# Input-turning and duplication chunks on TensorE rewritten from transposes to 64×64 identity matmuls

A Trainium2 kernel in raw Bass, reviewed for correctness before it was run.

## The reference

~~~python
import numpy as np
import jax
import jax.numpy as jnp
def _softmax(x, axis=-1):
    return jax.nn.softmax(x, axis=axis)
def _gelu(x):
    return jax.nn.gelu(x, approximate=True)
def _silu(x):
    return jax.nn.silu(x)
def _sigmoid(x):
    return jax.nn.sigmoid(x)
def _layernorm(x, axis=-1, eps=1e-05):
    m = jnp.mean(x, axis=axis, keepdims=True)
    v = jnp.var(x, axis=axis, keepdims=True)
    return (x - m) / jnp.sqrt(v + eps)
def _scatter_add(tgt, idx, src, axis=0):
    return tgt.at[idx].add(src)
def _segment_sum(src, seg, n):
    return jax.ops.segment_sum(src, seg, n)
kernel_name = 'mk_conv_preact_d2_conv_nhwc768_r2_3e757d'
def setup_inputs(seed: int=0):
    np.random.seed(seed)
    _w = jnp.asarray
    def _rec_inputs():
        import jax
        import jax.numpy as jnp
        _gk = jax.random.key(seed)
        x = -0.0004039 + 1 * jax.random.normal(jax.random.fold_in(_gk, 1), (4, 32, 32, 384), jnp.float32)
        return x
    x = _rec_inputs()
    def _L0_conv_setup():
        import jax, jax.numpy as jnp
        import numpy as np
        B_, H_, W_, DM = (4, 32, 32, 384)
        DI = int(0.5 * DM)
        N = 16
        R = -(-DM // 16)
        K = 4
        def selective_scan(xs, dts, As, Bs, Cs, Dsk):
            u = jnp.moveaxis(xs, -1, 0)
            d = jnp.moveaxis(dts, -1, 0)
            Bt = jnp.moveaxis(Bs, -1, 0)
            Ct = jnp.moveaxis(Cs, -1, 0)
            def step(h, inp):
                u_t, d_t, B_t, C_t = inp
                dA = jnp.exp(d_t[..., None] * As)
                h = h * dA + (d_t * u_t)[..., None] * B_t[:, :, None, :]
                y = jnp.einsum('bkcn,bkn->bkc', h, C_t)
                return (h, y)
            h0 = jnp.zeros(u.shape[1:] + (As.shape[-1],), u.dtype)
            _, ys = jax.lax.scan(step, h0, (u, d, Bt, Ct))
            ys = jnp.moveaxis(ys, 0, -1)
            return ys + Dsk[None, :, :, None] * xs
        key = jax.random.key(seed)
        ks = jax.random.split(key, 8)
        s = lambda i, shape, sc=0.02: jax.random.normal(ks[i], shape, jnp.float32) * sc
        return dict(x=jax.random.normal(ks[0], (B_, H_, W_, DM), jnp.float32), in_proj_w=s(1, (2 * DI, DM)), conv_w=s(2, (DI, 1, 3, 3)), conv_b=jnp.zeros((DI,), jnp.float32), x_proj_w=s(3, (K, R + 2 * N, DI)), dt_projs_w=s(4, (K, DI, R)), dt_projs_b=s(5, (K, DI)), A_logs=jnp.log(jnp.tile(jnp.arange(1, N + 1, dtype=jnp.float32)[None, :], (K * DI, 1))), Ds=jnp.ones((K * DI,), jnp.float32), out_norm_g=jnp.ones((DI,), jnp.float32), out_norm_b=jnp.zeros((DI,), jnp.float32), out_proj_w=s(6, (DM, DI)))
    _L0_conv_all = _L0_conv_setup()
    _L0_conv_in = {k: v for k, v in _L0_conv_all.items() if k in ('in_proj_w', 'conv_w', 'conv_b', 'x_proj_w', 'dt_projs_w', 'dt_projs_b', 'A_logs', 'Ds', 'out_norm_g', 'out_norm_b', 'out_proj_w')}
    del _L0_conv_all
    def _L1_conv_setup():
        import jax, jax.numpy as jnp
        import numpy as np
        B, H, W, C = (32, 32, 32, 384)
        E = 4
        TOPK = 2
        HD = int(C * 0.25)
        key = jax.random.key(seed)
        ks = jax.random.split(key, 7)
        x = jax.random.normal(ks[0], (B, H, W, C), dtype=jnp.float32)
        router_w = jax.random.normal(ks[1], (E, C), dtype=jnp.float32) * 0.02
        router_b = jnp.zeros((E,), dtype=jnp.float32)
        fc1_w = jax.random.normal(ks[2], (E, HD, C), dtype=jnp.float32) * (1.0 / np.sqrt(C))
        fc1_b = jax.random.normal(ks[3], (E, HD), dtype=jnp.float32) * 0.01
        fc2_w = jax.random.normal(ks[4], (E, C, HD), dtype=jnp.float32) * (1.0 / np.sqrt(HD))
        fc2_b = jax.random.normal(ks[5], (E, C), dtype=jnp.float32) * 0.01
        return {'x': x, 'router_w': router_w, 'router_b': router_b, 'fc1_w': fc1_w, 'fc1_b': fc1_b, 'fc2_w': fc2_w, 'fc2_b': fc2_b}
    _L1_conv_all = _L1_conv_setup()
    _L1_conv_in = {k: v for k, v in _L1_conv_all.items() if k in ('router_w', 'router_b', 'fc1_w', 'fc1_b', 'fc2_w', 'fc2_b')}
    del _L1_conv_all
    return {'x': x, 'L0_conv_in_proj_w': _L0_conv_in['in_proj_w'], 'L0_conv_conv_w': _L0_conv_in['conv_w'], 'L0_conv_conv_b': _L0_conv_in['conv_b'], 'L0_conv_x_proj_w': _L0_conv_in['x_proj_w'], 'L0_conv_dt_projs_w': _L0_conv_in['dt_projs_w'], 'L0_conv_dt_projs_b': _L0_conv_in['dt_projs_b'], 'L0_conv_A_logs': _L0_conv_in['A_logs'], 'L0_conv_Ds': _L0_conv_in['Ds'], 'L0_conv_out_norm_g': _L0_conv_in['out_norm_g'], 'L0_conv_out_norm_b': _L0_conv_in['out_norm_b'], 'L0_conv_out_proj_w': _L0_conv_in['out_proj_w'], 'L1_conv_router_w': _L1_conv_in['router_w'], 'L1_conv_router_b': _L1_conv_in['router_b'], 'L1_conv_fc1_w': _L1_conv_in['fc1_w'], 'L1_conv_fc1_b': _L1_conv_in['fc1_b'], 'L1_conv_fc2_w': _L1_conv_in['fc2_w'], 'L1_conv_fc2_b': _L1_conv_in['fc2_b']}
def reference(x, L0_conv_in_proj_w, L0_conv_conv_w, L0_conv_conv_b, L0_conv_x_proj_w, L0_conv_dt_projs_w, L0_conv_dt_projs_b, L0_conv_A_logs, L0_conv_Ds, L0_conv_out_norm_g, L0_conv_out_norm_b, L0_conv_out_proj_w, L1_conv_router_w, L1_conv_router_b, L1_conv_fc1_w, L1_conv_fc1_b, L1_conv_fc2_w, L1_conv_fc2_b):
    import jax
    import jax.numpy as jnp
    def _L0_conv_ref(x, in_proj_w, conv_w, conv_b, x_proj_w, dt_projs_w, dt_projs_b, A_logs, Ds, out_norm_g, out_norm_b, out_proj_w):
        import jax, jax.numpy as jnp
        import numpy as np
        B_, H_, W_, DM = (4, 32, 32, 384)
        DI = int(0.5 * DM)
        N = 16
        R = -(-DM // 16)
        K = 4
        def selective_scan(xs, dts, As, Bs, Cs, Dsk):
            u = jnp.moveaxis(xs, -1, 0)
            d = jnp.moveaxis(dts, -1, 0)
            Bt = jnp.moveaxis(Bs, -1, 0)
            Ct = jnp.moveaxis(Cs, -1, 0)
            def step(h, inp):
                u_t, d_t, B_t, C_t = inp
                dA = jnp.exp(d_t[..., None] * As)
                h = h * dA + (d_t * u_t)[..., None] * B_t[:, :, None, :]
                y = jnp.einsum('bkcn,bkn->bkc', h, C_t)
                return (h, y)
            h0 = jnp.zeros(u.shape[1:] + (As.shape[-1],), u.dtype)
            _, ys = jax.lax.scan(step, h0, (u, d, Bt, Ct))
            ys = jnp.moveaxis(ys, 0, -1)
            return ys + Dsk[None, :, :, None] * xs
        B, H, W, _ = x.shape
        L = H * W
        xz = x @ in_proj_w.T
        xh, z = jnp.split(xz, 2, axis=-1)
        xc = jnp.transpose(xh, (0, 3, 1, 2))
        xc = jax.lax.conv_general_dilated(xc, conv_w, (1, 1), 'SAME', feature_group_count=DI)
        xc = jax.nn.silu(xc + conv_b[None, :, None, None])
        x_flat = xc.reshape(B, DI, L)
        x_t = jnp.transpose(xc, (0, 1, 3, 2)).reshape(B, DI, L)
        x_hwwh = jnp.stack([x_flat, x_t], 1)
        xs = jnp.concatenate([x_hwwh, jnp.flip(x_hwwh, -1)], 1)
        x_dbl = jnp.einsum('bkdl,kcd->bkcl', xs, x_proj_w)
        dts, Bs, Cs = jnp.split(x_dbl, [R, R + N], axis=2)
        dts = jnp.einsum('bkrl,kdr->bkdl', dts, dt_projs_w)
        dts = jax.nn.softplus(dts + dt_projs_b[None, :, :, None])
        As = -jnp.exp(A_logs).reshape(K, DI, N)
        out_y = selective_scan(xs, dts, As, Bs, Cs, Ds.reshape(K, DI))
        inv_y = jnp.flip(out_y[:, 2:4], -1)
        wh_y = jnp.transpose(out_y[:, 1].reshape(B, DI, W, H), (0, 1, 3, 2)).reshape(B, DI, L)
        invwh_y = jnp.transpose(inv_y[:, 1].reshape(B, DI, W, H), (0, 1, 3, 2)).reshape(B, DI, L)
        y = out_y[:, 0] + inv_y[:, 0] + wh_y + invwh_y
        y = jnp.transpose(y, (0, 2, 1)).reshape(B, H, W, DI)
        mu = y.mean(-1, keepdims=True)
        var = y.var(-1, keepdims=True)
        y = (y - mu) / jnp.sqrt(var + 1e-05) * out_norm_g + out_norm_b
        y = y * jax.nn.silu(z)
        return y @ out_proj_w.T
    def _L1_conv_ref(x, router_w, router_b, fc1_w, fc1_b, fc2_w, fc2_b):
        import jax, jax.numpy as jnp
        import numpy as np
        B, H, W, C = (32, 32, 32, 384)
        E = 4
        TOPK = 2
        HD = int(C * 0.25)
        b, h, w, c = x.shape
        xt = x.reshape(b, h * w, c)
        logits = jnp.einsum('bsc,ec->bse', xt, router_w) + router_b
        probs = jax.nn.softmax(logits, axis=-1)
        topk_w, topk_idx = jax.lax.top_k(probs, TOPK)
        topk_w = topk_w / (jnp.sum(topk_w, axis=-1, keepdims=True) + 1e-08)
        combine = jnp.sum(jax.nn.one_hot(topk_idx, E, dtype=xt.dtype) * topk_w[..., None], axis=-2)
        hmid = jax.nn.gelu(jnp.einsum('bsc,ehc->bseh', xt, fc1_w) + fc1_b, approximate=False)
        hw = hmid * combine[..., None]
        out = jnp.einsum('bseh,ech->bsc', hw, fc2_w)
        out = out + jnp.einsum('bse,ec->bsc', combine, fc2_b)
        return out.reshape(b, h, w, c)
    def _gn(v, G=32, eps=1e-05):
        B_, H_, W_, C_ = v.shape
        g = v.reshape(B_, H_, W_, G, C_ // G)
        m = jnp.mean(g, axis=(1, 2, 4), keepdims=True)
        s = jnp.var(g, axis=(1, 2, 4), keepdims=True)
        return ((g - m) / jnp.sqrt(s + eps)).reshape(v.shape)
    def _ln_c(v, eps=1e-06):
        m = jnp.mean(v, axis=-1, keepdims=True)
        s = jnp.var(v, axis=-1, keepdims=True)
        return (v - m) / jnp.sqrt(s + eps)
    def _ln_t(v, eps=1e-05):
        m = jnp.mean(v, axis=-1, keepdims=True)
        s = jnp.var(v, axis=-1, keepdims=True)
        return (v - m) / jnp.sqrt(s + eps)
    def _to_tokens(v):
        B_, H_, W_, C_ = v.shape
        return v.reshape(B_, H_ * W_, C_)
    def _from_tokens(t, like):
        return t.reshape(like.shape)
    x = x + _L0_conv_ref(_gn(x), L0_conv_in_proj_w, L0_conv_conv_w, L0_conv_conv_b, L0_conv_x_proj_w, L0_conv_dt_projs_w, L0_conv_dt_projs_b, L0_conv_A_logs, L0_conv_Ds, L0_conv_out_norm_g, L0_conv_out_norm_b, L0_conv_out_proj_w)
    x = x + _L1_conv_ref(_gn(x), L1_conv_router_w, L1_conv_router_b, L1_conv_fc1_w, L1_conv_fc1_b, L1_conv_fc2_w, L1_conv_fc2_b)
    return x
_drawn_inputs = setup_inputs
def setup_inputs(seed=0):
    import zlib
    import numpy as np
    out = dict(_drawn_inputs(seed))
    spreads = {'L0_conv_conv_b': (0.0, 0.1),
     'L0_conv_Ds': (1.0, 0.6),
     'L0_conv_out_norm_g': (1.0, 0.2),
     'L0_conv_out_norm_b': (0.0, 0.314),
     'L1_conv_router_b': (0.0, 0.1)}
    factors = {'L0_conv_x_proj_w': 64.0,
     'L0_conv_dt_projs_w': 64.0,
     'L0_conv_dt_projs_b': 64.0,
     'L0_conv_A_logs': 64.0,
     'L1_conv_fc1_b': 8.0,
     'L1_conv_fc2_b': 8.0}
    for name, (base, spread) in spreads.items():
        noise = np.random.default_rng([zlib.crc32(name.encode()), seed]).standard_normal(out[name].shape)
        drawn = base * np.exp(spread * noise) if base else spread * noise
        out[name] = jnp.asarray(drawn.astype(out[name].dtype))
    for name, factor in factors.items():
        out[name] = (out[name] * factor).astype(out[name].dtype)
    return out
~~~

## The kernel before

This version passed the check below.

Parts that the change does not touch are left out, as marked.

~~~python
from contextlib import ExitStack
import concourse.bass as bass
from concourse import mybir
F32 = mybir.dt.float32
BF16 = mybir.dt.bfloat16
ALU = mybir.AluOpType
ACT = mybir.ActivationFunctionType
AX_X = mybir.AxisListType.X
P = 128
BATCH = 4
HW = 32
L = HW * HW
C = 384
NC = C // P
GN_GROUPS = 32
DI = 192
HALF = DI - P
N = 16
R = 24
DIRS = 4
KIND = 3
PAIRS = BATCH // 2
TT = L // P
PAD = HW + 2
EXPERTS = 4
HID = 96
BANK = 512
PIECES = 3
PR = 32
TURN = TT * PR // P
LOGITS = 64
KEPT = ("wout", "gam", "bet", "wr", "rb", "b1", "b2", "spread", "eyeb", "wdt", "apar", "dpar", "mask", "ones")
PROJ = 4
UNITS = 4 * BATCH
CG = 3
NP = N // 2
STEPS = NP * CG
BLK = 8
RING = 4
CROWS = 3
TRIPLES = 4
LAG = 7
BEHIND = {LAG: 1, LAG + 1: 2, LAG + 2: 2, LAG + 3: 1, LAG + 4: 1, LAG + 5: 1}
CARRIES = {(2, 11): 0, (2, 12): 1, (2, 14): 2, (2, 15): 3, (3, 8): 4, (3, 11): 5}
ROUND_AT = (7, 10, 13)
ROUNDS = 3
AHEAD = 2
LN2 = 0.693147
LOG_MAX = 80.0
Y_STORED = 16 * 3
LAST_U = UNITS - 1
KINDS = (2, 0, 1)
XD = ((0, 2, 1, 3), (0, 1, 2, 3))
# ... lines 54 to 60 left out
def halves():
    return [slice(q * BANK, (q + 1) * BANK) for q in range(L // BANK)]
def unit_of(u):
    return u // 4, u // 2 % 2, u % 2
# ... lines 65 to 69 left out
CHUNK = {}
# ... lines 71 to 77 left out
def by_block(t):
    return t.rearrange("p (j k) -> p k j", k=BLK)
def turned_from(t):
    return t.rearrange("p (j k w) -> p k w j", k=BLK, w=HW)
def turned_to(t):
    return t.rearrange("p (k w j) -> p k w j", k=BLK, w=HW)
def load_rows(sp, d, keep, shared, u):
    b, o, s = unit_of(u)
# ... lines 86 to 88 left out
def load_u(sp, d, keep, shared, b, what):
    part = slice(b % 2 * HALF, (b % 2 + 1) * HALF)
    src = d["u"][b // 2] if what == "skip" else d["ub"][b // 2, ("flat", "turned").index(what)]
    sp.dma_start(keep["u01"][:], src[b % 2]).then_inc(shared["u_in"], 16)
    for lh in range(2):
        dst, rest = keep["u2"][lh * HALF:(lh + 1) * HALF], src[2, part]
        if what == "skip":
            sp.dma_start(dst, rest[:, halves()[lh]]).then_inc(shared["u_in"], 16)
        else:
            sp.dma_start(dst.rearrange("c (k j) -> c k j", k=BLK),
                         rest.rearrange("c (k r j) -> c k r j", k=BLK, r=2)[:, :, lh]).then_inc(shared["u_in"], 16)
def round_cols(r):
    return slice(r * BANK, (r + 1) * BANK)
def tokens(t, blk):
    return t[:, blk * P:(blk + 1) * P]
class Units:
    def __init__(self, nc, ctx, keep, ys, shared):
        def sb(name, shape, dt=F32):
            return ctx.enter_context(nc.sbuf_tensor("m_" + name, shape, dt))
        def sem(name):
            return ctx.enter_context(nc.semaphore("m_" + name))
        self.nc, self.keep, self.shared = nc, keep, shared
        flat = {k: ys[k][:].rearrange("p a l -> p (a l)") for k in ("y0", "y1")}
        self.zs, self.ez = flat["y0"][:, 0:ROUNDS * BANK], flat["y0"][:, ROUNDS * BANK:]
        self.dt_of = self.zs.rearrange("p (k c) -> p k c", k=BLK)
        self.lnz = flat["y1"][:, 0:ROUNDS * BANK]
        self.dup = (ys["y1"], sb("dup", [P, CG, L]))
        self.wz = flat["y1"][:, ROUNDS * BANK:]
        self.ut = sb("ut", [P, BLK, DI])
        self.dtut = sb("dtut", [P, 2, BLK, DI])
        self.bt = sb("bt", [P, 2, N, BLK])
        self.amin = sb("amin", [P, UNITS // BATCH * STEPS])
        self.aneg = sb("aneg", [P, UNITS // BATCH * STEPS])
        self.dsum = sb("dsum", [P, 2])
        self.dd = keep["area"][:].rearrange("p a l -> p (a l)").rearrange("p (n k j) -> p n k j", n=N, k=BLK)
        self.pm = ctx.enter_context(nc.psum_tensor("m_pm", [P, BANK], F32))
        self.chunk_done = sem("chunk_done")
        self.chunk_taken = sem("chunk_taken")
        self.amin_ready = sem("amin_ready")
        self.aexp_ready = sem("aexp_ready")
        self.aneg_ready = sem("aneg_ready")
        self.dsum_ready = sem("dsum_ready")
        self.abs_ready = sem("abs_ready")
        self.exp_ready = sem("exp_ready")
        self.w_ready = sem("w_ready")
        self.ln_ready = sem("ln_ready")
        self.short_ready = sem("short_ready")
        self.log_ready = sem("log_ready")
        self.floor_ready = sem("floor_ready")
        self.dt_ready = sem("dt_ready")
        self.dtu_ready = sem("dtu_ready")
        self.d_even = sem("d_even")
        self.d_odd = sem("d_odd")
        self.b_row = sem("b_row")
    def build_d(self, eng, tt, u, piece):
        eng.wait_ge(self.chunk_taken, CHUNK[u, "BT", 0] + 1)
        need(eng, self.b_row, STEPS * (u - 1) + 6 * (piece + 1) if u else 0)
        rows_n = slice(4 * piece, 4 * piece + 4)
        shape = [P, 4 * BLK, HALF]
        tt(self.dd[:, rows_n].rearrange("p n k j -> p (n k) j"),
           self.bt[:, u % 2, rows_n].rearrange("p n k -> p (n k)").unsqueeze(2).broadcast_to(shape),
           self.keep["mask"][:].unsqueeze(1).broadcast_to(shape), ALU.mult).then_inc(self.d_odd if piece % 2 else self.d_even, 1)
    def chunk(self, pe, u, what, i):
        b, o, s = unit_of(u)
        pm, rows, u01, u2, eye = self.pm, self.keep["rows"], self.keep["u01"], self.keep["u2"], self.keep["eye"]
        need(pe, self.chunk_taken, CHUNK[u, what, i])
        if what == "Z":
            pe.wait_ge(self.shared["rows_in"], 16 * 2 * (u + 1))
            for x in range(2):
                mm = pe.matmul(pm[:, x * DI:(x + 1) * DI], tokens(rows[0:R + 1], 2 * i + x), self.keep["wdt"][:, o + 2 * s],
                               start=True, stop=True)
        if what == "BT":
            for blk in range(BLK):
                mm = pe.transpose(pm[:, blk * N:(blk + 1) * N], tokens(rows[PR:PR + N], blk), eye[PR:PR + N, PR:PR + N])
        if what == "UT":
            if u and i:
                need(pe, self.dt_ready, ROUNDS * u + i - 1)
            pe.wait_ge(self.shared["u_in"], 16 * 3 * (u_load(b, ("flat", "turned")[o]) + 1))
            for lh in range(2):
                part = slice(lh * HALF, (lh + 1) * HALF)
                for x in range(2):
                    blk = 2 * i + x
                    pe.matmul(pm[part, x * DI + P:(x + 1) * DI], u2[part, blk * HALF:(blk + 1) * HALF], eye[part, part],
                              start=True, stop=True)
                mm = pe.transpose(pm[:, lh * DI:lh * DI + P], tokens(u01[:], 2 * i + lh), eye[:])
        if what == "DUP":
            pe.wait_ge(self.dt_ready, ROUNDS * (u + 1))
            g, r = i // 2, i % 2
            here = slice(r * HALF, (r + 1) * HALF)
            for blk in range(BLK):
                group = self.dt_of[here, blk, g * HALF:(g + 1) * HALF]
                pe.matmul(pm[HALF:P, blk::BLK], group, eye[here, here], start=True, stop=True)
                mm = pe.transpose(pm[0:HALF, blk::BLK], group, eye[here, here])
        mm.then_inc(self.chunk_done, 1)
    def take_chunk(self, act, u, what, i):
        nc, pm = self.nc, self.pm
        act.wait_ge(self.chunk_done, CHUNK[u, what, i] + 1)
        if what == "Z":
            need(act, self.dtu_ready, u)
            need(act, self.dt_ready, ROUNDS * u)
            dst, src = self.zs[:, 2 * DI * i:2 * DI * (i + 1)], pm[:, 0:2 * DI]
        if what == "BT":
            need(act, self.d_even, 2 * (u - 1))
            need(act, self.d_odd, 2 * (u - 1))
            dst = self.bt[:, u % 2].rearrange("p n k -> p k n")
            src = pm[:, 0:BLK * N].rearrange("p (k n) -> p k n", k=BLK)
        if what == "UT":
            need(act, self.dtu_ready, u)
            dst, src = self.ut[:, 2 * i:2 * i + 2], pm[:, 0:2 * DI].rearrange("p (x c) -> p x c", x=2)
        if what == "DUP":
            dst, src = self.dup[u % 2][:, i // 2, halves()[i % 2]], pm[:]
        if what == "Z" and u:
            nc.scalar.copy(dst, src)
            nc.scalar.activation(self.ez[:, 2 * DI * i:2 * DI * (i + 1)], src, ACT.Abs).then_inc(self.chunk_taken, 1)
        else:
            nc.scalar.copy(dst, src).then_inc(self.chunk_taken, 1)
    def exponent(self, act, u, part):
        nc, zs, ez = self.nc, self.zs, self.ez
        if part == 0:
            act.wait_ge(self.chunk_taken, CHUNK[u, "Z", 3] + 1)
            nc.scalar.activation(ez, zs, ACT.Abs).then_inc(self.abs_ready, 1)
        if part == 1:
            if u:
                act.wait_ge(self.chunk_taken, CHUNK[u, "Z", 3] + 1)
            else:
                act.wait_ge(self.abs_ready, 1)
            nc.scalar.activation(ez, ez, ACT.Exp, scale=-1.0).then_inc(self.exp_ready, 1)
        if part == 2:
            act.wait_ge(self.exp_ready, u + 1)
            nc.scalar.activation(self.wz, ez, ACT.Identity, bias=1.0).then_inc(self.w_ready, 1)
    def build_rows(self, act, u, piece, lo, hi):
        if lo == 0:
            act.wait_ge(self.chunk_taken, CHUNK[u, "BT", 0] + 1)
            need(act, self.b_row, STEPS * (u - 1) + 6 * (piece + 1) if u else 0)
        for at in range(lo, min(hi, 4 * BLK)):
            n, blk = 4 * piece + at // BLK, at % BLK
            row = self.nc.scalar.activation(self.dd[:, n, blk], self.keep["mask"][:], ACT.Identity,
                                            scale=self.bt[:, u % 2, n, blk:blk + 1])
        if hi >= 4 * BLK:
            row.then_inc(self.d_even, 1)
    def times_u(self, dve, u):
# ... lines 230 to 234 left out
class Norm:
    def __init__(self, nc, ctx, keep, ys):
        def sb(name, shape):
            return ctx.enter_context(nc.sbuf_tensor("n_" + name, shape, F32))
        def sem(name):
            return ctx.enter_context(nc.semaphore("n_" + name))
        self.nc, self.keep, self.ys = nc, keep, ys
        self.yt, self.sz = (ys[k][:].rearrange("p a l -> p (a l)").rearrange("p (t b c) -> p t b c", b=2, c=DI) for k in ("y1", "y0"))
        self.rest = keep["u01"][:].rearrange("p (t c) -> p t c", c=P)
        self.st = sb("st", [P, TT, 2, 6])
        self.mv = sb("mv", [P, TT, 2, 2])
# ... lines 246 to 263 left out
    def turn(self, pe, ps, t):
        for kind in range(KIND):
            mm = pe.transpose(ps[:, kind * P:(kind + 1) * P], self.ys["y0"][:, kind, t * P:(t + 1) * P], self.keep["eye"][:])
        mm.then_inc(self.yt_done, 1)
    def take(self, act, ps, pair, t):
        act.wait_ge(self.yt_done, pair * TT + t + 1)
        self.nc.scalar.copy(self.yt[:, t, :, 0:P], ps[:, 0:2 * P].rearrange("p (b c) -> p b c", b=2))
        return self.nc.scalar.copy(self.yt[:, t, :, P:DI], ps[:, 2 * P:3 * P].rearrange("p (b c) -> p b c", b=2))
    def stats(self, dve, t):
        for b in range(2):
# ... lines 274 to 296 left out
    def gate(self, dve, pair, half):
        ts = slice(half * TT // 2, (half + 1) * TT // 2)
        whole = self.yt[:, ts].rearrange("p t b c -> p (t b) c")
        shape = [P, TT, DI]
        tt = self.nc.vector.tensor_tensor
        dve.wait_ge(self.normal, pair * TT + ts.stop)
        self.link(dve, tt(whole, whole, self.keep["gam"][:].unsqueeze(1).broadcast_to(shape), ALU.mult))
        self.link(dve, tt(whole, whole, self.keep["bet"][:].unsqueeze(1).broadcast_to(shape), ALU.add))
        dve.wait_ge(self.sz_in, 16 * (pair + 1))
        tt(self.rest[:, ts].rearrange("p t (b c) -> p t b c", b=2), self.yt[:, ts, :, P:DI], self.sz[:, ts, :, P:DI], ALU.mult)
        tt(self.yt[:, ts, :, 0:P], self.yt[:, ts, :, 0:P], self.sz[:, ts, :, 0:P], ALU.mult).then_inc(self.gate_ready, 1)
    def gated(self, t, kind):
        return self.rest[:, t] if kind == 2 else self.yt[:, t, kind, 0:P]
def head(nc, d, keep, keep_from, ys, m, shared):
    with ExitStack() as ctx:
        def sb(name, shape, dt=F32):
            return ctx.enter_context(nc.sbuf_tensor("h_" + name, shape, dt))
        def sem(name):
            return ctx.enter_context(nc.semaphore("h_" + name))
        eye, gavg = keep["eye"], keep["gavg"]
        win = sb("win", [P, NC, C])
        wx = sb("wx", [P, 4, P])
# ... lines 319 to 326 left out
        xb = (ys["y01"][:], m.dtut[:, 1].rearrange("p k c -> p (k c)")[:, 0:L])
        zt = sb("zt", [P, TT, 2 * DI])
        dbl = sb("dbl", [P, 2, L])
        st = sb("st", [P, NC, 2, 6])
# ... lines 331 to 337 left out
        big = [ctx.enter_context(nc.psum_tensor(f"h_big{i}", [P, L], F32)) for i in range(2)]
        pz = [ctx.enter_context(nc.psum_tensor(f"h_pz{i}", [P, BANK], F32)) for i in range(2)]
        pst = ctx.enter_context(nc.psum_tensor("h_pst", [P, BANK], F32))
        weights_in = {name: sem(f"{name}_in") for name in ("eye", "gavg", "win", "conv_p", "wx")}
        x_in = [sem(f"x_in{b}") for b in range(BATCH)]
        xt_out = [sem(f"xt_out{b}") for b in range(BATCH)]
# ... lines 344 to 365 left out
        U_STORED = 16 * KIND
# ... lines 367 to 379 left out
        def _(sp):
# ... lines 381 to 394 left out
            def weights(**tiles):
                for name, t in tiles.items():
                    sp.dma_start(t[:], d[name]).then_inc(weights_in[name], 16)
            weights(eye=eye)
            for b in range(BATCH):
                if b >= 2:
# ... lines 401 to 441 left out
        def _(pe):
            pe.wait_ge(weights_in["eye"], 16)
            def big_for(*use):
                at = order.index(use)
# ... lines 446 to 448 left out
            def transposes(b):
                pe.wait_ge(x_in[b], 16)
                for c in range(NC):
                    buf = big_for("T", b, c)
                    for t in range(TT):
                        mm = pe.transpose(buf[:, t * P:(t + 1) * P], xin[b % 2][:, t, c * P:(c + 1) * P], eye[:])
                    mm.then_inc(turned, 1)
            def averages(b, step):
# ... lines 457 to 474 left out
            def in_proj_x(pair, kinds):
                pe.wait_ge(xn_ready, 2 * (pair + 1))
                pe.wait_ge(weights_in["win"], 16)
                for kind in kinds:
                    buf = big_for("X", pair, kind)
                    for q in halves():
# ... lines 481 to 483 left out
                        else:
                            for b in range(2):
                                for c in range(NC):
                                    mm = pe.matmul(buf[b * HALF:(b + 1) * HALF, q], win[:, c, P:DI], xn[b][:, c, q],
                                                   start=(c == 0), stop=(c == NC - 1))
                    mm.then_inc(xh_done, 1)
            def in_proj_z(pair, tiles):
                for t in tiles:
                    i = pair * TT + t
                    need(pe, z_ready, i - 1)
                    for b in range(2):
                        for c in range(NC):
                            mm = pe.matmul(pz[i % 2][:, b * DI:(b + 1) * DI], xn[b][:, c, t * P:(t + 1) * P], win[:, c, DI:C],
                                           start=(c == 0), stop=(c == NC - 1))
                    mm.then_inc(z_done, 1)
            def x_proj(pair, ats):
                pe.wait_ge(weights_in["wx"], 16)
                bufs = [big_for("P", pair, at) for at in ats]
                for q in halves():
                    for at, buf in zip(ats, bufs):
                        o, b = XD[pair][at] // 2, XD[pair][at] % 2
                        pe.wait_ge(xc_ready, KIND * pair + 2 + b)
                        pe.matmul(buf[:, q], wx[:, 2 * o], xc[:, b, q], start=True, stop=False)
                    for at, buf in zip(ats, bufs):
                        o, b = XD[pair][at] // 2, XD[pair][at] % 2
                        rest_rows = slice(b * HALF, (b + 1) * HALF)
                        mm = pe.matmul(buf[:, q], wx[rest_rows, 2 * o + 1], xc[rest_rows, 2, q], start=False, stop=True)
                        if q.start:
                            mm.then_inc(xd_done, 1)
# ... lines 513 to 552 left out
        def _(act):
# ... lines 554 to 570 left out
            def silu_z(pair, tiles):
                for t in tiles:
                    i = pair * TT + t
                    act.wait_ge(z_done, i + 1)
                    need(act, z_out, 16 * pair)
                    nc.scalar.activation(zt[:, t], pz[i % 2][:, 0:2 * DI], ACT.Silu).then_inc(z_ready, 1)
            def silu_conv(pair, kind):
                i = pair * KIND + KINDS.index(kind)
# ... lines 579 to 584 left out
                need(act, ub_out[0], 16 * i)
                nc.scalar.activation(xb[0].rearrange("p (k j) -> p k j", k=BLK), by_block(acc[:, kind]),
                                     ACT.Silu, bias=bias).then_inc(xb_ready, 1)
                need(act, ub_out[1], 16 * i)
                nc.scalar.activation(turned_to(xb[1]), turned_from(acc[:, kind]), ACT.Silu, bias=bias).then_inc(xb_ready, 1)
            def take_xd(pair, at):
# ... lines 591 to 598 left out
                else:
                    nc.scalar.copy(dst[0:3 * PR].rearrange("p (k j) -> p k j", k=BLK), by_block(src[0:3 * PR]))
                    nc.scalar.copy(dst[3 * PR:P], src[3 * PR:P, :]).then_inc(xd_taken, 1)
            copy_xt(0)
# ... lines 603 to 658 left out
            act.wait_ge(turned, NC * BATCH)
            m.build_rows(act, 0, 2, 0, 2 * BLK)
        def convolve(eng, pair, kind, taps=range(9)):
            eng.wait_ge(weights_in["conv_p"], 16)
# ... lines 663 to 674 left out
        def _(dve):
            chain = ctx.enter_context(nc.semaphore("h_chain"))
# ... lines 677 to 749 left out
def scan(nc, d, keep, ys, m, norm, shared):
    with ExitStack() as ctx:
        def sb(name, shape, dt=F32):
            return ctx.enter_context(nc.sbuf_tensor("s_" + name, shape, dt))
        def sem(name):
            return ctx.enter_context(nc.semaphore("s_" + name))
        eye, u01, u2 = (keep[k] for k in ("eye", "u01", "u2"))
        m.wz = sb("wz", [P, ROUNDS * BANK])[:]
        zs, ez, wz, pm, dd, dtut = m.zs, m.ez, m.wz, m.pm, m.dd, m.dtut
        aneg, dsum, dup = m.aneg, m.dsum, m.dup
        a = sb("a", [P, RING, L])
# ... lines 761 to 763 left out
        pb = ctx.enter_context(nc.psum_tensor("s_pb", [P, 2, L], F32))
        py = ctx.enter_context(nc.psum_tensor("s_py", [P, L], F32))
        py2 = ctx.enter_context(nc.psum_tensor("s_py2", [P, BANK], F32))
# ... lines 767 to 779 left out
        LAST = UNITS * STEPS
        U_LOADED = 16 * 3
        def flow(s):
            return slice(None, None, -1) if s else slice(None)
        def taken(b, o):
            return 2 * b + o
        @block.sync
        def _(sp):
            def load_crow(n):
                u = n // NP
                b, o, s = unit_of(u)
                need(sp, hc_ready, 2 * (n - CROWS + 1))
                for par in range(2):
                    row = d["xd"][b, o, 3 * PR + s * N + 2 * (n % NP) + par]
                    sp.dma_start(crow[par * HALF:(par + 1) * HALF, n % CROWS], row.partition_broadcast(HALF))\
                      .then_inc(crow_in[n % CROWS], 16)
            def store_y(b):
                sp.wait_ge(y_taken, 2 * (taken(b, 1) + 1))
                part = slice(b % 2 * HALF, (b % 2 + 1) * HALF)
                sp.dma_start(d["y"][b // 2, b % 2], y01[:]).then_inc(y_stored[b // 2], 16)
                rows = d["y"][b // 2, 2, part].rearrange("c (h x w) -> x c h w", x=2, w=HW // 2)
                for x in range(2):
                    sp.dma_start(rows[x], y2[x * HALF:(x + 1) * HALF].rearrange("c (h w) -> c h w", w=HW // 2))\
                      .then_inc(y_stored[b // 2], 16)
            for u in range(UNITS):
# ... lines 805 to 832 left out
        def _(pe):
            def spread_b(u, i):
# ... lines 835 to 841 left out
                need(pe, h_ready, step - 1)
                for blk in range(BLK):
                    for r in range(2):
                        here = slice(r * HALF, (r + 1) * HALF)
                        for par in range(2):
                            mm = pe.matmul(pb[par * HALF:(par + 1) * HALF, step % 2, r * BANK + blk:(r + 1) * BANK:BLK],
                                           dtut[here, u % 2, blk, g * HALF:(g + 1) * HALF], dd[here, 2 * n + par, blk],
                                           start=True, stop=True)
                mm.then_inc(b_row, 1)
            def carry(b, piece, made):
                pe.wait_ge(y_added, made)
                if piece < 4:
                    q, w = halves()[piece // 2], piece % 2
                    mm = pe.matmul(py[:, q].rearrange("p (w h) -> p w h", h=HW)[:, w * HW // 4:(w + 1) * HW // 4], eye[:],
                                   y01[:].rearrange("p (h w) -> p w h", w=HW)[:, piece * HW // 4:(piece + 1) * HW // 4],
                                   start=False, stop=False)
                else:
                    for x in range(2):
                        lh = x ^ (piece - 4)
                        here, cols = slice(lh * HALF, (lh + 1) * HALF), slice(x * HW // 2, (x + 1) * HW // 2)
                        mm = pe.matmul(py2[x * HALF:(x + 1) * HALF].rearrange("p (w h) -> p w h", h=HW)[:, :, lh * HW // 2:(lh + 1) * HW // 2],
                                       eye[here, here], y2[here].rearrange("p (h w) -> p w h", w=HW)[:, cols], start=False, stop=False)
                mm.then_inc(y_carried, 1)
                pe.wait_ge(y_carried, len(CARRIES) * b + piece + 1)
            def add_y(n, part):
                b, o, s = unit_of(n // NP)
                first, last = n % (2 * NP) == 0, n % (2 * NP) == 2 * NP - 1
                if first and part == 0:
                    need(pe, y_taken, 2 * taken(b, o))
                at = n % TRIPLES * CG
                pe.wait_ge(hc_ready, 2 * n + (1 if part == 0 else 2))
                need(pe, y_added, CG * n + part)
                for r in range(2):
                    here = slice(r * HALF, (r + 1) * HALF)
                    into = (part + r) % CG
                    opens, closes = first and part == (0, 0, 1)[into], last and part == (2, 1, 2)[into]
                    for x in range(2):
                        if into < 2:
                            dst, src = py[x * HALF:(x + 1) * HALF, halves()[into]], h[here, at + x, halves()[into]]
                        else:
                            dst, src = py2[x * HALF:(x + 1) * HALF], h[here, at + 2, halves()[x]]
                        mm = pe.matmul(dst, eye[here, here], src, start=opens, stop=closes)
                mm.then_inc(y_added, 1)
            def summed(u, i):
                held = u > 0 and u % 2 == 0
                return max(0, u * STEPS + i + 1 - LAG - (BEHIND.get(i, 0) if held else 0))
            for u in range(UNITS):
                for i in range(STEPS):
# ... lines 890 to 900 left out
                    elif 6 <= i < 6 + TT:
# ... lines 902 to 905 left out
                        need(pe, norm.yt_taken, t)
                        norm.turn(pe, pm, t)
            for step in range(LAST - LAG, LAST):
                add_y(step // CG, step % CG)
        @block.scalar
        def _(act):
            def logarithm(u, r):
                act.wait_ge(exp_ready, u + 1)
                act.wait_ge(chunk_taken, CHUNK[u, "BT", 0] + 1 + (r + 2 if u % 2 == 0 else 0))
                need(act, dt_ready, ROUNDS * u + r)
                nc.scalar.activation(pm[:], ez[:, round_cols(r)], ACT.Ln, bias=1.0).then_inc(ln_ready, 1)
            def share(k):
                return 4 * BLK * k // 12
            def decay(step):
                u, i = step // STEPS, step % STEPS
# ... lines 921 to 935 left out
            for u in range(UNITS):
                b, o, s = unit_of(u)
                for i in range(STEPS):
# ... lines 939 to 957 left out
                    if u == LAST_U and 6 <= i < 6 + TT:
                        norm.take(act, pm, 0, i - 6).then_inc(norm.yt_taken, 1)
            norm.root(act, 0)
            norm.normalise(act, 0)
            take_y(BATCH - 1)
        @block.vector
        def _(dve):
            def softplus(u, r, part):
                at = round_cols(r)
                count = ROUNDS * u + r + 1
                if part == 0:
                    dve.wait_ge(w_ready, u + 1)
                    dve.wait_ge(ln_ready, count)
                    nc.vector.scalar_tensor_tensor(pm[:], wz[:, at], -1.0, pm[:], ALU.add, ALU.subtract).then_inc(short_ready, 1)
                if part == 1:
                    dve.wait_ge(short_ready, count)
                    nc.vector.tensor_tensor(pm[:], ez[:, at], pm[:], ALU.subtract).then_inc(log_ready, 1)
                if part == 2:
                    dve.wait_ge(log_ready, count)
                    nc.vector.scalar_tensor_tensor(pm[:], ez[:, at], LN2, pm[:], ALU.mult, ALU.max).then_inc(floor_ready, 1)
                if part == 3:
                    dve.wait_ge(floor_ready, count)
                    nc.vector.scalar_tensor_tensor(zs[:, at], zs[:, at], 0.0, pm[:], ALU.max, ALU.add).then_inc(dt_ready, 1)
            def take_y(b):
                dve.wait_ge(y_added, CG * NP * (4 * b + 2))
                dve.wait_ge(u_in, U_LOADED * (u_load(b, "skip") + 1))
                if b:
                    dve.wait_ge(y_stored[(b - 1) // 2], Y_STORED * ((b - 1) % 2 + 1))
                nc.vector.scalar_tensor_tensor(y01[:], u01[:], dsum[:, 0:1], py[:], ALU.mult, ALU.add).then_inc(y_taken, 1)
                nc.vector.scalar_tensor_tensor(y2[:], u2[:], dsum[:, 1:2], py2[:], ALU.mult, ALU.add).then_inc(y_taken, 1)
            def step_h(step):
                s, n = step // STEPS % 2, step // CG
# ... lines 990 to 1021 left out
        def _(pool):
            def times_c(n, groups):
                at, c = n % TRIPLES * CG, crow[:, n % CROWS]
                pool.wait_ge(crow_in[n % CROWS], 32 * (n // CROWS + 1))
                pool.wait_ge(h_ready, CG * n + groups.stop)
                here = h[:, at + groups.start:at + groups.stop]
                nc.gpsimd.tensor_tensor(here, here, c.unsqueeze(1).broadcast_to([P, groups.stop - groups.start, L]),
                                        ALU.mult).then_inc(hc_ready, 1)
            for u in range(UNITS):
# ... lines 1031 to 1037 left out
def tail(nc, d, keep, ys, norm, shared):
    with ExitStack() as ctx:
        def sb(name, shape, dt=F32):
            return ctx.enter_context(nc.sbuf_tensor("t_" + name, shape, dt))
        def sem(name):
            return ctx.enter_context(nc.semaphore("t_" + name))
        eye, gavg, wout, gam, bet, wr, rb, b1, b2, spread, eyeb = (
            keep[k] for k in ("eye", "gavg", "wout", "gam", "bet", "wr", "rb", "b1", "b2", "spread", "eyeb"))
        w1, w2 = sb("w1", [P, NC, C]), sb("w2", [P, NC, C])
        yg = sb("yg", [P, KIND, L])
# ... lines 1048 to 1074 left out
        big = [ctx.enter_context(nc.psum_tensor(f"t_big{i}", [P, L], F32)) for i in range(2)]
        small = [ctx.enter_context(nc.psum_tensor(f"t_small{i}", [P, BANK], F32)) for i in range(3)]
        stat = ctx.enter_context(nc.psum_tensor("t_stat", [P, BANK], F32))
# ... lines 1078 to 1139 left out
        def together(b):
            return slice(b, BATCH) if b >= 2 else slice(b, b + 1)
        def op_at(b, c):
            return projected.index((b, c)) + 1
# ... lines 1144 to 1153 left out
        def _(sp):
            def load_xt(b, dst, chunks):
                sp.dma_start(dst, d["xt"][b, chunks].rearrange("c p l -> p c l")).then_inc(xt_in[b], 16)
            load_xt(0, area[:, 0:NC], slice(0, NC))
            load_xt(1, area[:, NC:2 * NC], slice(0, NC))
            load_xt(3, area[:, 2 * NC:BLK], slice(0, 2))
            load_xt(3, xt3[:].unsqueeze(1), slice(2, NC))
            sp.dma_start(w1[:], d["w1"]).then_inc(w1_in, 16)
            sp.dma_start(w2[:], d["w2"]).then_inc(w2_in, 16)
# ... lines 1163 to 1165 left out
            sp.wait_ge(x1_ready, op_at(0, NC - 1))
            load_xt(2, area[:, 0:NC], slice(0, NC))
            sp.wait_ge(norm.yt_done, 2 * TT)
            sp.dma_start(norm.sz.rearrange("p t b c -> p t (b c)"), d["sz"][1]).then_inc(norm.sz_in, 16)
# ... lines 1170 to 1177 left out
        def _(pe):
# ... lines 1179 to 1181 left out
            def gated_back(pair, kind, half):
                pe.wait_ge(norm.gate_ready, 2 * pair + half + 1)
                for t in range(half * TT // 2, (half + 1) * TT // 2):
                    mm = pe.transpose(big_of("BK", pair, kind)[:, t * P:(t + 1) * P], norm.gated(t, kind), eye[:])
                if half:
                    mm.then_inc(back_done, 1)
            def project(b, c, q):
                return pe.matmul(big_of("OP", b, c)[:, q], wout[:, 0, c * P:(c + 1) * P], yg[:, b % 2, q], start=True, stop=False)
            def project_rest(b, c, q):
                r = slice(b % 2 * HALF, (b % 2 + 1) * HALF)
                return pe.matmul(big_of("OP", b, c)[:, q], wout[r, 1, c * P:(c + 1) * P], yg[r, 2, q], start=False, stop=True)
            def project_one(b, c):
                pe.wait_ge(yg_ready, KIND * (b // 2 + 1))
# ... lines 1195 to 1229 left out
            def logits(b):
                pe.wait_ge(small_taken, little.index(("LR", b)) + 1)
                need(pe, lg_ready, b)
                for j in range(TURN):
                    mm = pe.transpose(stat[:, LOGITS + j * P:LOGITS + (j + 1) * P], lrow[:, j * P:(j + 1) * P], eye[:])
                mm.then_inc(lg_done, 1)
            def first_layer(b, j):
# ... lines 1237 to 1248 left out
            def spread_weights(b, j):
                pe.wait_ge(small_taken, little.index(("CT", b)) + 1)
                for q in halves():
                    mm = pe.matmul(big_of("SP", b, j)[:, q], spread[:, j * P:(j + 1) * P], combt[0:PR, q], start=True, stop=True)
                mm.then_inc(sp_done, 1)
            def second_layer(b, t):
                if t == 0:
                    pe.wait_ge(w2_in, 16)
                    pe.wait_ge(hw_ready, NC * (b + 1))
                    pe.wait_ge(b2_ready, 5)
                tok = slice(t * P, (t + 1) * P)
                ps = small_of("F2", b, t)[:, 0:C]
                pe.matmul(ps, combt[:, tok], b2_parts[:], start=True, stop=False, skip_group_check=True)
                for j in range(NC):
                    pe.matmul(ps, hid[:, j, tok], w2[:, j], start=False, stop=False, skip_group_check=True)
                for c in range(NC):
                    mm = pe.matmul(ps[:, c * P:(c + 1) * P], x1[:, b, c, tok], eye[:], start=False, stop=(c == NC - 1),
                                   is_transpose=True, skip_group_check=True)
                mm.then_inc(f2_done, 1)
            work = {"YT": y_to_tokens, "BK": gated_back, "OA": project_one, "OB": finish_one, "OJ": project_both,
# ... lines 1269 to 1351 left out
        def _(dve):
            chain = ctx.enter_context(nc.semaphore("t_chain"))
# ... lines 1354 to 1358 left out
            V = nc.vector
# ... lines 1360 to 1473 left out
def kept(nc, ctx, d):
    def sb(name, shape, dt=F32):
        return ctx.enter_context(nc.sbuf_tensor("k_" + name, shape, dt))
    keep = dict(
        eye=sb("eye", [P, P]), eyeb=sb("eyeb", [P, P], BF16), gavg=sb("gavg", [P, NC * NC, P]),
        wout=sb("wout", [P, 2, C]),
        gam=sb("gam", [P, DI]), bet=sb("bet", [P, DI]), wr=sb("wr", [P, NC, PR]), rb=sb("rb", [P, EXPERTS]),
        b1=sb("b1", [P, NC]), b2=sb("b2", [PIECES * PR, C]),
        spread=sb("spread", [PR, C], BF16),
    )
    keep["area"] = sb("area", [P, BLK, L])
    keep["rows"] = sb("rows", [2 * PR, L])
    keep["ones"] = keep["rows"][R:R + 1]
    keep["u01"] = sb("u01", [P, L])
    keep["u2"] = sb("u2", [P, BANK])
    keep["wdt"] = sb("wdt", [R + 1, DIRS, DI])
    keep["apar"] = sb("apar", [P, DIRS * STEPS])
    keep["dpar"] = sb("dpar", [P, 2, DIRS])
    keep["mask"] = sb("mask", [P, HALF])
    from_dram = dict(wout=d["wout"], gam=d["ln_g"].partition_broadcast(P), bet=d["ln_b"].partition_broadcast(P), wr=d["wr"],
                     rb=d["rb"].partition_broadcast(P), b1=d["b1"], b2=d["b2"], spread=d["spread"],
                     eyeb=d["eyeb"], wdt=d["wdt"], apar=d["apar"], dpar=d["dpar"], mask=d["mask"], ones=d["ones"])
    return keep, from_dram
def bass_vision_mamba_moe(nc, x, eye, win, wx, gavg, conv_p, ones, wdt, apar, dpar, mask, wout, ln_g, ln_b, wr, rb, w1, b1, w2, b2, spread, eyeb, out):
    def scratch(name, shape, dt=F32):
        return nc.dram_tensor("scratch_" + name, shape, dt, kind="Internal").ap()
    d = dict(
        x=x.rearrange("b h w c -> b (h w) c"), eye=eye, win=win, wx=wx, gavg=gavg, conv_p=conv_p, ones=ones, wdt=wdt,
        apar=apar, dpar=dpar, mask=mask, wout=wout, ln_g=ln_g, ln_b=ln_b, wr=wr, rb=rb, w1=w1, b1=b1, w2=w2, b2=b2, spread=spread, eyeb=eyeb,
        out=out.rearrange("b h w c -> b (h w) c"),
# ... lines 1504 to 1506 left out
    with ExitStack() as ctx:
        keep, keep_from = kept(nc, ctx, d)
        def sem(name):
            return ctx.enter_context(nc.semaphore(name))
# ... lines 1511 to 1515 left out
        def sb(name, shape):
            return ctx.enter_context(nc.sbuf_tensor("y_" + name, shape, F32))
# ... lines 1518 to 1524 left out
def lay_out(np, a):
# ... lines 1526 to 1567 left out
    b2[:, 0:PIECES * EXPERTS] = np.tile(a["L1_conv_fc2_b"], (PIECES, 1))
# ... lines 1569 to 1571 left out
    spread[0:PIECES * EXPERTS] = np.tile(np.arange(EXPERTS)[:, None] == e[None, :], (PIECES, 1))
# ... lines 1573 to 1575 left out
_INS = ["x", "eye", "win", "wx", "gavg", "conv_p", "ones", "wdt", "apar", "dpar", "mask", "wout", "ln_g", "ln_b", "wr", "rb", "w1", "b1", "w2",
        "b2", "spread", "eyeb"]
def kernel(**inputs):
# ... lines 1579 to 1587 left out
    for name in _INS:
        a = _np.ascontiguousarray(laid[name])
        arrays[f"in_{name}_dram"] = a
        args.append(nc.dram_tensor(f"in_{name}_dram", a.shape, _mybir.dt.from_np(a.dtype), kind="ExternalInput").ap())
    args.append(nc.dram_tensor("out_0_dram", (BATCH, HW, HW, C), F32, kind="ExternalOutput").ap())
# ... lines 1593 to 1596 left out
~~~

## The change

Two chunk kinds that turn data through the shared PSUM bank `pm`, `UT` and `DUP`, are to use only plain matmuls against 64×64 blocks of the identity. In `UT` each full 128×128 transpose of `u01` becomes four 64×64 products, walked diagonal by diagonal through `swap` and `toks`, so that all work of the chunk stays in one tiling mode and tiles can overlap. In `DUP` the matmul and transpose pair becomes one loop over the two output halves. The layout that ScalarE copies out of `pm` is meant to stay the same.

~~~diff
--- before.py
+++ after.py
@@ -163,23 +163,27 @@
         if what == "UT":
             if u and i:
                 need(pe, self.dt_ready, ROUNDS * u + i - 1)
             pe.wait_ge(self.shared["u_in"], 16 * 3 * (u_load(b, ("flat", "turned")[o]) + 1))
-            for lh in range(2):
-                part = slice(lh * HALF, (lh + 1) * HALF)
-                for x in range(2):
-                    blk = 2 * i + x
-                    pe.matmul(pm[part, x * DI + P:(x + 1) * DI], u2[part, blk * HALF:(blk + 1) * HALF], eye[part, part],
-                              start=True, stop=True)
-                mm = pe.transpose(pm[:, lh * DI:lh * DI + P], tokens(u01[:], 2 * i + lh), eye[:])
+            for x in range(2):
+                blk = 2 * i + x
+                for toks in range(2):
+                    out = slice(toks * HALF, (toks + 1) * HALF)
+                    pe.matmul(pm[out, x * DI + P:(x + 1) * DI], u2[out, blk * HALF:(blk + 1) * HALF], eye[out, out], start=True, stop=True)
+                for swap in range(2):
+                    for toks in range(2):
+                        out = slice(toks * HALF, (toks + 1) * HALF)
+                        part = slice((toks ^ swap) * HALF, (toks ^ swap) * HALF + HALF)
+                        mm = pe.matmul(pm[out, x * DI + part.start:x * DI + part.stop], tokens(u01[part], blk)[:, out], eye[part, part],
+                                       start=True, stop=True)
         if what == "DUP":
             pe.wait_ge(self.dt_ready, ROUNDS * (u + 1))
             g, r = i // 2, i % 2
             here = slice(r * HALF, (r + 1) * HALF)
             for blk in range(BLK):
-                group = self.dt_of[here, blk, g * HALF:(g + 1) * HALF]
-                pe.matmul(pm[HALF:P, blk::BLK], group, eye[here, here], start=True, stop=True)
-                mm = pe.transpose(pm[0:HALF, blk::BLK], group, eye[here, here])
+                for par in range(2):
+                    mm = pe.matmul(pm[par * HALF:(par + 1) * HALF, blk::BLK], self.dt_of[here, blk, g * HALF:(g + 1) * HALF], eye[here, here],
+                                   start=True, stop=True)
         mm.then_inc(self.chunk_done, 1)
     def take_chunk(self, act, u, what, i):
         nc, pm = self.nc, self.pm
         act.wait_ge(self.chunk_done, CHUNK[u, what, i] + 1)
~~~

## The check

The check is the build for the chip, then a run in the instruction-level simulator with its race detector on. The run must end, and the outputs must be finite and agree with the reference within bounds. The ways it can end:

A. it passes
B. a data race: two accesses to the same memory (SBUF, PSUM or DRAM) that nothing orders, a PSUM bank conflict among them
C. a semaphore race: a wait that different increments can meet, or an increment or clear that is not ordered with a wait and can change what the wait sees
D. deadlock or hang: instructions wait on each other for ever, whether the build finds the cycle, the simulator stops, or the run times out
E. NaN or inf turns up in an output or on the way
F. wrong values: finite, but they differ from the reference by more than the check allows
G. a read of memory that was never written or still holds another tile's data, or an access out of bounds
H. the build refuses the kernel: no space, an operand or instruction that the hardware rules do not allow, or a check of the builder such as low-precision accumulation
I. the chip stops the program with an error

## The review, before the run

**Layout of UT.** The operand `tokens(u01[part], blk)[:, out]` holds 64 channels by 64 tokens, and `eye[part, part]` starts on the same partitions. The product is tokens by channels. It lands at `pm[out, x*DI + part.start : x*DI + part.stop]`, where the old transpose put it. The `u2` matmuls keep their operands. Per `x`, columns 0–63, 64–127 and 128–191 are written for both token halves. All 384 columns that `take_chunk` copies are therefore filled, and there is no unwritten read.

**Layout of DUP.** Both halves receive `group.T` through the same identity block. Only the row tile `r` is used within a chunk, and the two column tiles go to different partitions. This is safe.

**Semaphores.** There is still one `chunk_done` increment per chunk, on the last matmul. Matmuls complete in program order, and `spread_b` already relies on a single increment after a set of tiles. `need(pe, self.chunk_taken, CHUNK[u, what, i])` still holds each chunk until ScalarE has drained the last one. The waits on `u_in` and `dt_ready` are unchanged, so the DMA that refills `u01` and the softplus use of `pm` keep their order. No new wait exists, so no new cycle can form.

**Accumulation bits.** Every product has `start=True, stop=True`. A later start clears bits in the bank, not data, and nothing accumulates here. This is safe.

**Numerics.** The operands are finite fp32 times an identity. The `u2` part and half of `DUP` already went through the same kind of matmul.

**Writes inside TensorE.** This is the place that deserves the least trust. Call a tile (row, column), taken from the operand's and the output's start partitions. For each `x` the sequence in UT is:

- `u2`: (0,0), (64,64)
- `swap` 0: (0,0), (64,64)
- `swap` 1: (64,0), (0,64)

All of it goes into the single bank `pm`. The (0,0) matmul of `swap` 0 writes partitions 0–63 from row tile 0. The (64,0) matmul of `swap` 1 writes the same partitions of the same bank from row tile 64. The (64,64) and (0,64) matmuls do the same on partitions 64–127. At `x = 1` the (0,0) matmul meets the previous (64,0) again. No wait stands between any of these.

The columns are disjoint, but the Trainium skill's PSUM page counts by bank and 32-partition quadrant. It says two TensorE writes from different row tiles of one tiling mode into one bank and quadrant collide, and it measured an error from four fp32 columns up. Here there are 64 columns.

The diagonal order might seem to help, because (64,64) sits between (0,0) and (64,0). The skill's TensorE page, however, describes row and column tiles running together and gives the output as one bank per row tile. (64,0) shares neither row tile nor column tile with (0,64). It shares only the row with (64,64), and column tiles overlap. So (64,0) may run beside the second (0,0).

The old code had no such pair. Its 64-row matmuls were only (0,0) and (64,64), on separate partitions, with full-array transposes between them.

The rest of the kernel keeps row tiles apart:

- `spread_b` sends row `r` to bank `r`.
- `add_y` uses `into = (part + r) % CG` and waits with `need(pe, y_added, CG * n + part)` before a bank changes row tile.
- `carry` splits the two diagonals, `lh = x ^ (piece - 4)`, into separate pieces. It ends each with `pe.wait_ge(y_carried, ...)`, although their columns are also disjoint.

The new UT loop has the same two diagonals without that wait. A version that passes would need the checker to treat TensorE writes to disjoint columns as ordered by issue.

**Operand rules.** Tiles at (64,0) and (0,64) with K = M = 64 already occur in `spread_b`, so the build should accept them.

Chances: A 34%, B 57%, C 1%, D 1%, E 1%, F 2%, G 1%, H 2%, I 1%.

Forecast: B

## The result

The version failed with a data race.

~~~text
PsumBankConflict: PSUM bank conflict (core 0): PE WRITE(m_pm) and the earlier PE WRITE(m_pm) both use PSUM bank 0, partitions 0-31, and nothing orders them: the earlier instruction is PE instruction #295 and engine PE is only synchronized with PE instructions through #292. PSUM collision: two Tensor Engine matmuls from different row tiles (stationary operands at SBUF partitions 0 and 64, tiling mode 64x64) write the same PSUM bank quadrant (partitions 0-63 and 0-63) without ordering. The PE array runs different row tiles of one tiling mode concurrently; on trn2 this is NRT error 1004 (PSUM_COLLISION) at 4 or more fp32 columns per matmul and silently wrong sums at 1-2 columns. Order the two with a semaphore wait, or put them on different banks. (neuron-cc's scheduler fences such pairs, in a pass concourse does not run; Tile serializes the accesses to each PSUM bank.)
Prior Instruction I-534 :  PE Matmult out=[dt.float32@m_pm_set:[[512, 64], [1, 64]]] in=[dt.float32@k_eye_set:[[128, 64], [1, 64]], dt.float32@k_u01_set:[[1024, 64], [1, 64]]] start_tensor_calc=True stop_tensor_calc=True tile_size=(64, 64) tile_position=(0, 0) 
Current Instruction I-536 :  PE Matmult out=[dt.float32@m_pm_set+64:[[512, 64], [1, 64]]] in=[dt.float32@k_eye_set+8256:[[128, 64], [1, 64]], dt.float32@k_u01_set+65536:[[1024, 64], [1, 64]]] start_tensor_calc=True stop_tensor_calc=True tile_size=(64, 64) tile_position=(64, 0) 
~~~

## The repair

A later version passed the same check. Against the failing version:

~~~diff
--- before.py
+++ after.py
@@ -118,18 +118,19 @@
         self.dtut = sb("dtut", [P, 2, BLK, DI])
         self.bt = sb("bt", [P, 2, N, BLK])
         self.amin = sb("amin", [P, UNITS // BATCH * STEPS])
         self.aneg = sb("aneg", [P, UNITS // BATCH * STEPS])
         self.dsum = sb("dsum", [P, 2])
         self.dd = keep["area"][:].rearrange("p a l -> p (a l)").rearrange("p (n k j) -> p n k j", n=N, k=BLK)
         self.pm = ctx.enter_context(nc.psum_tensor("m_pm", [P, BANK], F32))
         self.chunk_done = sem("chunk_done")
         self.chunk_taken = sem("chunk_taken")
+        self.straight_done = sem("straight_done")
         self.amin_ready = sem("amin_ready")
         self.aexp_ready = sem("aexp_ready")
         self.aneg_ready = sem("aneg_ready")
         self.dsum_ready = sem("dsum_ready")
         self.abs_ready = sem("abs_ready")
         self.exp_ready = sem("exp_ready")
         self.w_ready = sem("w_ready")
         self.ln_ready = sem("ln_ready")
         self.short_ready = sem("short_ready")
@@ -158,29 +159,32 @@
                 mm = pe.matmul(pm[:, x * DI:(x + 1) * DI], tokens(rows[0:R + 1], 2 * i + x), self.keep["wdt"][:, o + 2 * s],
                                start=True, stop=True)
         if what == "BT":
             for blk in range(BLK):
                 mm = pe.transpose(pm[:, blk * N:(blk + 1) * N], tokens(rows[PR:PR + N], blk), eye[PR:PR + N, PR:PR + N])
         if what == "UT":
             if u and i:
                 need(pe, self.dt_ready, ROUNDS * u + i - 1)
             pe.wait_ge(self.shared["u_in"], 16 * 3 * (u_load(b, ("flat", "turned")[o]) + 1))
-            for x in range(2):
-                blk = 2 * i + x
-                for toks in range(2):
-                    out = slice(toks * HALF, (toks + 1) * HALF)
-                    pe.matmul(pm[out, x * DI + P:(x + 1) * DI], u2[out, blk * HALF:(blk + 1) * HALF], eye[out, out], start=True, stop=True)
-                for swap in range(2):
+            for swap in range(2):
+                for x in range(2):
+                    blk = 2 * i + x
                     for toks in range(2):
                         out = slice(toks * HALF, (toks + 1) * HALF)
                         part = slice((toks ^ swap) * HALF, (toks ^ swap) * HALF + HALF)
+                        if swap == 0:
+                            pe.matmul(pm[out, x * DI + P:(x + 1) * DI], u2[out, blk * HALF:(blk + 1) * HALF], eye[out, out],
+                                      start=True, stop=True)
                         mm = pe.matmul(pm[out, x * DI + part.start:x * DI + part.stop], tokens(u01[part], blk)[:, out], eye[part, part],
                                        start=True, stop=True)
+                if swap == 0:
+                    mm.then_inc(self.straight_done, 1)
+                    pe.wait_ge(self.straight_done, 4 * (u // 2) + i + 1)
         if what == "DUP":
             pe.wait_ge(self.dt_ready, ROUNDS * (u + 1))
             g, r = i // 2, i % 2
             here = slice(r * HALF, (r + 1) * HALF)
             for blk in range(BLK):
                 for par in range(2):
                     mm = pe.matmul(pm[par * HALF:(par + 1) * HALF, blk::BLK], self.dt_of[here, blk, g * HALF:(g + 1) * HALF], eye[here, here],
                                    start=True, stop=True)
         mm.then_inc(self.chunk_done, 1)
~~~

## Which parts matter

Each of these was run through the same check:

- only the part of the repair at lines 127 to 127 (from `self.amin_ready = sem("amin_ready")`) of the failing version: failed with a data race, as before
- only the part of the repair at lines 167 to 172 (from `for x in range(2):`) of the failing version: failed with a data race, as before
- only the part of the repair at lines 176 to 178 (from `mm = pe.matmul(pm[out, x * DI + part.start:x * DI + part.stop], tokens`) of the failing version: failed with a data race, as before
- the repair without its part at lines 167 to 172 (from `for x in range(2):`) of the failing version: failed with a data race, as before
- the repair without its part at lines 176 to 178 (from `mm = pe.matmul(pm[out, x * DI + part.start:x * DI + part.stop], tokens`) of the failing version: failed with a data race, as before

## Why

The fault is the order of the rewritten `UT` loop, with nothing between its two diagonals. For each `x` the code issues six matmuls into the single bank `pm`. Their tile positions (row from the stationary operand, column from the output) are:

- the `u2` products: (0,0), (64,64)
- `swap` 0: (0,0), (64,64)
- `swap` 1: (64,0), (0,64)

The message names one pair, and its operands place both instructions:

- The earlier one, I-534, writes `m_pm` from offset 0 and reads `k_u01` from offset 0. Offset 0 means block 0, so `i` = 0, `x` = 0, `swap` 0, `toks` 0: partitions 0–63, columns 0–63, tile (0,0).
- The current one, I-536, reads `k_eye_set+8256`, which is 64·128 + 64. It reads `k_u01_set+65536`, which is 64·1024, so partition 64 and column 0. It writes from column 64. That is `x` = 0, `swap` 1, `toks` 0, tile (64,0), again on partitions 0–63.
- By the loop, the (64,64) product of `swap` 0 falls between them.

The columns are disjoint, but both writes fall in the same bank and partitions and come from row tiles 0 and 64. Issue order does not count. The tool says PE is synchronized only through #292, while the earlier write is #295. No line of the loop makes PE wait for one of its own matmuls.

By the same rule the loop holds more such pairs. The (64,64) and (0,64) products share partitions 64–127. The (64,0) product of `x` = 0 also meets the `u2` (0,0) product of `x` = 1. The message reports one pair.

The repair has three parts that work together:

- `self.straight_done = sem("straight_done")` only creates the semaphore. Alone it fails as before.
- The reordered loops put `for swap in range(2):` outside `for x in range(2):`. All straight products, `u2` included, now come before all crossed ones. Within each phase one row tile serves each half of the partitions, so one wait per chunk is enough.
- The last part puts the `u2` matmul back under `if swap == 0:`. It also adds `mm.then_inc(self.straight_done, 1)` and `pe.wait_ge(self.straight_done, 4 * (u // 2) + i + 1)`, which order the two phases.

The repair without the reordering also fails with the race. This does not show that a wait in the old loop order is useless. With the old loops, the second `if swap == 0:` falls after the inner `swap` loop, where `swap` is 1. The increment and the wait are then never emitted. A correctly placed wait between the diagonals of each `x` would still leave the pair across `x`, so it would need a second wait; this was not run.

This is a cure. The crossed products really wait for the completion of the last straight one, and matmuls complete in program order. After the crossed products, `need(pe, self.chunk_taken, CHUNK[u, what, i])` already holds the next chunk. The wait value fits one `UT` unit with four chunks per pair of units; the table that fixes this is left out, and the passing run supports it.

The `DUP` rewrite is unchanged in the passing version and has no part in the failure. Each of its chunks uses one row tile, `here`. Whether the rewrite makes the kernel faster is not shown.

## On a chip

It would probably do harm on a chip as well: the Trainium skill's PSUM page measured error 1004 on trn2 for two TensorE writes from different row tiles of one tiling mode into one bank and quadrant at four or more fp32 columns, and these matmuls write 64. This kernel itself was not run on a chip in that state.

## The review in hindsight

The review was right, and it named the pair that the tool reported. The deciding step was to list the tile position of all six matmuls per `x` and to count conflicts by bank and quadrant instead of by column: "The (0,0) matmul of `swap` 0 writes partitions 0–63 from row tile 0. The (64,0) matmul of `swap` 1 writes the same partitions of the same bank from row tile 64."

It then tested the escape that the diagonal order seems to offer, and saw that (64,64) standing between the two orders nothing. It also used the kernel's own habits as evidence. `carry` splits the same two diagonals into pieces and ends each with `pe.wait_ge(y_carried, ...)`.

Its note that the (0,0) product of `x` = 1 meets the previous (64,0) explains why the repair moves `swap` outside `x`. No real flaw stands in the reasoning.

## What to carry to other kernels

When a full-array transpose or matmul is split into 64×64 or 32×32 tiles, list the row tile and the output's bank and partitions of every product. Two row tiles of one tiling mode that write the same bank and quadrant need a completion wait or an explicit drain between them, or different banks; disjoint columns and issue order on the same engine do not count. Group the products so that each partition range keeps one row tile per phase, put a completion wait between the phases, and check what holds the next writer of that bank after the last phase. Check that the increment and the wait sit at the loop level where their condition is really met.
